# A change to a kernel

A Trainium2 kernel in Tile. Each change is traced through the code before it is run; then its result is given, and at the end why.

## The inputs

The reference program's inputs, by name, type and shape:

~~~text
x: float32 [2708, 128]
adj: float32 [2708, 2708]
L0_gnn_W: float32 [128, 128]
L0_gnn_b: float32 [128]
L1_gnn_Wq: float32 [1024, 128]
L1_gnn_Wk: float32 [1024, 128]
L1_gnn_Wv: float32 [1024, 128]
L1_gnn_Wo: float32 [128, 1024]
L2_gnn_W_n: float32 [128, 128]
L2_gnn_b_n: float32 [128]
L2_gnn_W_c: float32 [128, 128]
L2_gnn_b_c: float32 [128]
L2_gnn_gamma: float32 [128]
L2_gnn_beta: float32 [128]
L3_gnn_weight: float32 [128, 128]
L3_gnn_bias: float32 [128]
L3_gnn_w1: float32 [128, 256]
L3_gnn_b1: float32 [128]
~~~

## The kernel

This version passes the check below. Parts that the changes do not touch are left out, as marked.

~~~python
from contextlib import ExitStack
import concourse.bass as bass
import concourse.tile as tile
from concourse import mybir
from concourse.masks import make_identity
from concourse._compat import with_exitstack
FP = mybir.dt.float32
AF = mybir.ActivationFunctionType
ALU = mybir.AluOpType
AX = mybir.AxisListType
PSUM = bass.MemoryType.PSUM
DRAM = bass.MemoryType.DRAM
P = 128
BK = 512
HEAD = 8
GRP = 4
SLOT = 32
KS = 16
I32 = mybir.dt.int32
U32 = mybir.dt.uint32
FR = mybir.dt.float32r
MAX_LOGIT = 75
HI = -4096
def _cuts(n, w):
    return [(s, min(w, n - s)) for s in range(0, n, w)]
@with_exitstack
# ... lines 27 to 48 left out
):
    nc = tc.nc
    N, C = x.shape
    assert C == P
    HD = wq.shape[0]
    assert HD == C * HEAD
    KC = HD // P
    NG = C // GRP
    rows = _cuts(N, P)
    NT = len(rows)
    NF = N // P
    REM = N - NF * P
    cols = _cuts(N, BK)
    NC = len(cols)
    assert NC <= 6
    EPS = 1e-5
    const = ctx.enter_context(tc.tile_pool(name="const", bufs=1))
    keep = ctx.enter_context(tc.tile_pool(name="keep", bufs=1))
    dram = ctx.enter_context(tc.tile_pool(name="dram", bufs=1, space=DRAM))
    ident = const.tile([P, P], FP, name="ident")
    make_identity(nc, ident)
    ones = const.tile([P, P], FP, name="ones")
    nc.gpsimd.memset(ones, 1.0)
    eps = const.tile([P, 1], FP, name="eps")
    nc.gpsimd.memset(eps, EPS)
    x_sb = keep.tile([P, NT, C], FP, name="x_sb")
    deg = keep.tile([P, NT], FP, name="deg")
    nc.gpsimd.memset(deg, 1.0)
    adjT = dram.tile([N, N], FP, name="adjT")
    nbr = keep.tile([P, NT, KS], I32, name="nbr")
    nval = keep.tile([P, NT, KS], FP, name="nval")
    nc.gpsimd.memset(nval, 0.0)
    amin = keep.tile([P, NT], FP, name="amin")
    nc.gpsimd.memset(amin, 0.0)
    ovf = keep.tile([1, 1], I32, name="ovf")
    few = keep.tile([P, 1], FP, name="few")
    def neighbours(t, sz, a):
        nc.vector.tensor_reduce(amin[:sz, t : t + 1], a[:sz], axis=AX.X, op=ALU.min)
        yield
        for i in range(0, KS, 8):
            v = nval[:sz, t, i : i + 8]
            nc.vector.max(v, a[:sz])
            yield
            nc.vector.max_index(nbr[:sz, t, i : i + 8].bitcast(U32), v, a[:sz])
            yield
            if i + 8 < KS:
                nc.vector.match_replace(a[:sz], v, a[:sz], 0.0)
                yield
    def load_rows(eng, dst, src):
        if NF:
            eng.dma_start(dst[:, :NF], src[: NF * P].rearrange("(t p) c -> p t c", p=P))
        if REM:
            eng.dma_start(dst[:REM, NF], src[NF * P :])
    def store_rows(eng, dst, src):
        if NF:
            eng.dma_start(dst[: NF * P].rearrange("(t p) c -> p t c", p=P), src[:, :NF])
        if REM:
            eng.dma_start(dst[NF * P :], src[:REM, NF])
    load_rows(nc.sync, x_sb, x)
    def row_of(pool, src, name):
        r = pool.tile([1, src.shape[0]], FP, name=name)
        nc.sync.dma_start(r, src.rearrange("(o c) -> o c", o=1))
        return r
    def column_of(pool, src, name):
        r = pool.tile([src.shape[0], 1], FP, name=name)
        nc.sync.dma_start(r, src.rearrange("(c o) -> c o", o=1))
        return r
    def transposed(pool, work, ps, src, name):
        r, c = src.shape
        nr, ncc = r // P, c // P
        nat = work.tile([P, nr, c], FP, name=f"{name}_nat", tag="w_nat")
        nc.sync.dma_start(nat, src.rearrange("(t p) c -> p t c", p=P))
        dst = pool.tile([P, ncc, r], FP, name=name)
        for j in range(ncc):
            for i0, iw in _cuts(nr, 4):
                pt = ps.tile([P, BK], FP, name="w_ps", tag="tr")
# ... lines 125 to 130 left out
    def norm_relu(pool, ps, name):
        h = pool.tile([P, NT, C], FP, name=f"h_{name}")
        hT = pool.tile([C, N], FP, name=f"hT_{name}")
        mv = pool.tile([P, NT, 2], FP, name=f"mv_{name}")
        nc.gpsimd.memset(mv, 1.0)
        for t, (_, sz) in enumerate(rows):
            st = pool.tile([P, nc.vector.BN_STATS_DIM], FP, name="ln_st", tag="ln_st", bufs=3)
            nc.vector.bn_stats(st[:sz], x_sb[:sz, t])
            nc.vector.bn_aggr(mv[:sz, t], st[:sz])
        rstd = pool.tile([P, NT], FP, name=f"rstd_{name}")
        nc.scalar.activation(rstd, mv[:, :, 1], AF.Sqrt, bias=eps)
        nc.vector.reciprocal(rstd, rstd)
        for t, (_, sz) in enumerate(rows):
# ... lines 144 to 148 left out
        for t0, tw in _cuts(NT, 4):
            pt = ps.tile([P, BK], FP, name="ln_ps", tag="tr")
# ... lines 151 to 159 left out
    with ExitStack() as ph:
        lp = ph.enter_context(tc.tile_pool(name="l0", bufs=1))
        ap = ph.enter_context(tc.tile_pool(name="l0_adj", bufs=3))
        tp = ph.enter_context(tc.tile_pool(name="l0_adjT", bufs=3))
        ps = ph.enter_context(tc.tile_pool(name="l0_ps", bufs=4, space=PSUM))
        pm = ph.enter_context(tc.tile_pool(name="l0_pm", bufs=2, space=PSUM))
        w0_sb = lp.tile([C, C], FP, name="w0_sb")
        nc.sync.dma_start(w0_sb, w0)
        b0_sb = row_of(lp, b0, "b0_sb")
        for t, (r0, sz) in enumerate(rows):
            a = ap.tile([P, N], FP, name="a_nat")
            nc.sync.dma_start(a[:sz], adj[r0 : r0 + sz])
            nc.vector.reduce_sum(deg[:sz, t : t + 1], a[:sz], axis=AX.X)
            at = tp.tile([P, NT, P], FP, name="a_tr")
            for m0, mw in _cuts(NT, 4):
                pt = ps.tile([P, 4, P], FP, name="a_ps", tag="tr")
# ... lines 176 to 188 left out
        dinv = lp.tile([P, NT], FP, name="dinv")
# ... lines 190 to 192 left out
        fc = lp.tile([P, NT, C], FP, name="fc")
        for t, (r0, sz) in enumerate(rows):
            pf = pm.tile([P, C], FP, name="fc_ps", tag="mm")
# ... lines 196 to 198 left out
        for t, (r0, sz) in enumerate(rows):
            at = tp.tile([P, NT, P], FP, name="a_tr")
            load_rows(nc.sync, at[:, :, :sz], adjT[:, r0 : r0 + sz])
            po = pm.tile([P, C], FP, name="l0_o", tag="mm")
# ... lines 203 to 209 left out
    VW = HEAD + 1
    QKV = 3 * HEAD + 1
    q_at, k_at, v_at = (slice(i * HEAD, (i + 1) * HEAD) for i in range(3))
    qkv_c = dram.tile([P, N + 1, QKV], FP, name="qkv_c")
    o_c = dram.tile([P, N, HEAD], FP, name="o_c")
    KW = NF * P + P
    q_n = dram.tile([N, C, HEAD], FP, name="q_n")
    kv_n = dram.tile([N, C, 2 * HEAD], FP, name="kv_n")
    more_n = dram.tile([N, C, VW], FP, name="more_n")
    o_g = dram.tile([NG, P, GRP * NT * VW], FP, name="o_g")
    def runs(d, t0, n=P):
        sh, r = d * N % P, d * N // P + t0
        if sh + n <= P:
            return [(0, n, sh, r)]
        return [(0, P - sh, sh, r), (P - sh, n, 0, r + 1)]
    def from_heads(eng, dst, src, d, t0, nt, n=P):
        for p0, p1, c, r in runs(d, t0, n):
            eng.dma_start(dst[p0:p1], src[c : c + p1 - p0, r : r + nt])
    def to_heads(eng, dst, src, d, t0, nt, n=P):
        for p0, p1, c, r in runs(d, t0, n):
            eng.dma_start(dst[c : c + p1 - p0, r : r + nt], src[p0:p1])
    top = keep.tile([P, 4], FP, name="top")
    x1_d = dram.tile([N, C], FP, name="x1_d")
    store_rows(nc.sync, x1_d, x_sb)
    with ExitStack() as ph:
        lp = ph.enter_context(tc.tile_pool(name="l1p", bufs=1))
        wk_pool = ph.enter_context(tc.tile_pool(name="l1w", bufs=2))
        op = ph.enter_context(tc.tile_pool(name="l1o", bufs=2))
        ps = ph.enter_context(tc.tile_pool(name="l1p_ps", bufs=2, space=PSUM))
        pm = ph.enter_context(tc.tile_pool(name="l1p_pm", bufs=6, space=PSUM))
        def by_head(src, name, bound=None):
            nat = wk_pool.tile([P, KC, C], FP, name=f"{name}_nat", tag="w_nat")
            nc.sync.dma_start(nat, src.rearrange("(t p) c -> p t c", p=P))
            if bound is not None:
                sq = wk_pool.tile([P, KC, C], FP, name="sq")
                n2 = wk_pool.tile([P, KC], FP, name="n2")
# ... lines 246 to 248 left out
            dst = lp.tile([P, HEAD, C], FP, name=name)
            for i0, iw in _cuts(KC, 4):
                pt = ps.tile([P, BK], FP, name="w_ps", tag="tr")
# ... lines 252 to 263 left out
        _, hT = norm_relu(lp, ps, "1")
        zero = lp.tile([P, QKV], FP, name="zero")
        nc.gpsimd.memset(zero, 0.0)
        nc.sync.dma_start(qkv_c[:, N], zero)
        for c0, cw in cols:
            ot = op.tile([P, BK, QKV], FP, name="qkv")
            nc.gpsimd.memset(ot[:, :, 3 * HEAD :], 1.0)
            for i in range(3):
                for e in range(HEAD):
                    pq = pm.tile([P, BK], FP, name="qkv_ps", tag="mm")
# ... lines 274 to 283 left out
    def load_wo(lp, wk_pool, ps, tag):
        wo_nat = wk_pool.tile([P, HD], FP, name="wo_nat", tag=tag)
        nc.sync.dma_start(wo_nat, wo)
        wo_h = wo_nat.rearrange("p (c k) -> p k c", k=HEAD)
        woT = lp.tile([P, HEAD, C], FP, name="woT")
        for k0, kw in _cuts(HEAD, 4):
            pt = ps.tile([P, 4, C], FP, name="wo_ps", tag="tr")
            for k in range(kw):
                nc.tensor.transpose(pt[:, k], wo_h[:, k0 + k], ident)
            nc.vector.tensor_copy(woT[:, k0 : k0 + kw], pt[:, :kw])
        return woT
    def project_out(op, ps, woT, t):
        r0, sz = rows[t]
        o = op.tile([P, P, HEAD], FP, name="o_cr", tag="tmp")
# ... lines 298 to 301 left out
        po = ps.tile([P, C], FP, name="l1_o", tag="tr")
# ... lines 303 to 308 left out
    NB = -(-N // BK)
    BW = -(-N // NB // 2) * 2
    blocks = [min(b * BW, N - BW) for b in range(NB)]
    assert N % 2 == 0
    CH = 3
    with ExitStack() as ph:
        lp = ph.enter_context(tc.tile_pool(name="l1_c", bufs=1))
        knp = ph.enter_context(tc.tile_pool(name="l1_kn", bufs=1))
        kp = ph.enter_context(tc.tile_pool(name="l1_k", bufs=2))
        lg = ph.enter_context(tc.tile_pool(name="l1_lg", bufs=4))
        big = ph.enter_context(tc.tile_pool(name="l1_big", bufs=3))
        tm = ph.enter_context(tc.tile_pool(name="l1_tm", bufs=2))
        sm = ph.enter_context(tc.tile_pool(name="l1_sm", bufs=2))
        ps_l = ph.enter_context(tc.tile_pool(name="l1_psl", bufs=2, space=PSUM))
        ps_o = ph.enter_context(tc.tile_pool(name="l1_pso", bufs=1, space=PSUM))
        ps_t = ph.enter_context(tc.tile_pool(name="l1_pst", bufs=1, space=PSUM))
        LAG = 6
        cw = lp.tile([P, NT, KS], FP, name="c_w")
        HT = 12
        def split(raw, his, los):
            four = knp.tile([P, HT, GRP, 4, HEAD], FP, name="four")[:, : raw.shape[2]]
            f = [four[:, :, :, e].rearrange("p t i k -> p i t k") for e in range(4)]
            for e in his:
                nc.vector.tensor_scalar(
                    f[e].bitcast(I32), raw.bitcast(I32), HI, None, ALU.bitwise_and
                )
            for e in los:
                nc.gpsimd.tensor_tensor(f[e], raw, f[his[0]], ALU.subtract)
            return four
        def prepare(g, got):
            raw = kp.tile([P, GRP, NT, QKV], FP, name="raw")
            rest = kp.tile([P, GRP, SLOT], FP, name="v_rest")
# ... lines 341 to 354 left out
            kT = kp.tile([P, KW], FR, name="kT")
            qT = kp.tile([P, N], FR, name="qT")
            got.append((kT, qT, raw, rest))
            nc.gpsimd.memset(kT[:, NF * P :].bitcast(FP), 0.0)
            for at, his, los, dst in ((k_at, (0, 1), (2, 3), kT), (q_at, (0, 2), (1, 3), qT)):
                for m0, mw in _cuts(NT, 4):
# ... lines 361 to 364 left out
                    pt = ps_t.tile([P, BK], FP, name="f_ps", tag="tr")
# ... lines 366 to 382 left out
        def sums(g, oT):
            ro = lp.tile([P, NT, GRP, VW], FP, name="o_raw")
            for m0, mw in _cuts(NT, 4):
                pt = ps_t.tile([P, 4, GRP, SLOT], FP, name="o_ps", tag="tr")
# ... lines 387 to 402 left out
        def by_node(g):
            raw = big.tile([P, GRP, NT, QKV], FP, name="n_raw", tag="big")
            for i in range(GRP):
                from_heads(nc.sync, raw[:, i], qkv_c, g * GRP + i, 0, NT)
            yield "loaded"
            kv = lp.tile([P, NT, GRP, 2, HEAD], FP, name="n_kv", tag="n_kv")
            qn = lp.tile([P, NT, GRP, HEAD], FP, name="n_q")
            for dst, src in (
                (kv[:, :, :, 0], k_at),
                (kv[:, :, :, 1], v_at),
                (qn, q_at),
            ):
                nc.gpsimd.tensor_copy(dst, raw[:, :, :, src].rearrange("p i t k -> p t i k"))
                yield
            yield
            hs = slice(g * GRP, (g + 1) * GRP)
            store_rows(
                nc.sync,
                kv_n[:, hs].rearrange("n i k -> n (i k)"),
                kv.rearrange("p t i e k -> p t (i e k)"),
            )
            store_rows(
                nc.sync, q_n[:, hs].rearrange("n i k -> n (i k)"), qn.rearrange("p t i k -> p t (i k)")
            )
            yield
        def search(t):
            r0, sz = rows[t]
            a = big.tile([P, N], FP, name="an", tag="big")
            nc.sync.dma_start(a[:sz], adj[r0 : r0 + sz])
            yield "loaded"
            yield from neighbours(t, sz, a)
        def ahead(gens):
            gens = list(gens)
            next(gens[0])
            yield
            for a, b in zip(gens, gens[1:] + [None]):
                for n, _ in enumerate(a):
                    yield
                    if n == 0 and b is not None:
                        next(b)
                        yield
        S = 2
        def from_neighbours():
            nc.scalar.activation(cw, nval, AF.Exp, scale=2.0)
# ... lines 447 to 449 left out
            todo = [(t, s0) for t in range(NT) for s0 in range(0, KS, S)]
            qs, kvs, cs, accs = {}, {}, {}, {}
            def load(b):
                t, s0 = todo[b]
                r0, sz = rows[t]
                if s0 == 0:
                    qs[t] = tm.tile([P, C, HEAD], FP, name="c_q", tag="c_q")
                    nc.sync.dma_start(qs[t][:sz], q_n[r0 : r0 + sz])
                kvs[b] = big.tile([P, S, C, 2, HEAD], FP, name="c_kv", tag="big")
                for e in range(S):
                    nc.gpsimd.indirect_dma_start(
                        out=kvs[b][:sz, e].rearrange("p c e k -> p (c e k)"),
                        out_offset=None,
                        in_=kv_n.rearrange("n c k -> n (c k)"),
                        in_offset=bass.IndirectOffsetOnAxis(
                            ap=nbr[:sz, t, s0 + e : s0 + e + 1], axis=0
                        ),
                    )
            def logits(b):
                t, s0 = todo[b]
                sz = rows[t][1]
                cs[b] = sm.tile([P, S, C], FP, name="c_c")
                for e in range(S):
                    z = tm.tile([P, C, HEAD], FP, name="c_z", tag="tmp")
                    nc.vector.tensor_tensor(
                        z[:sz], kvs[b][:sz, e, :, 0], qs[t][:sz], ALU.mult
                    )
                    yield
                    nc.vector.reduce_sum(cs[b][:sz, e], z[:sz], axis=AX.X)
                    yield
            def values(b):
                t, s0 = todo[b]
                r0, sz = rows[t]
                c, kv = cs.pop(b), kvs.pop(b)
                if s0 == 0:
                    accs[t] = lp.tile([P, C, VW], FP, name="c_acc", tag="n_kv")
                    nc.gpsimd.memset(accs[t], 0.0)
                acc = accs[t]
                nc.vector.tensor_tensor(
                    c[:sz], c[:sz], cw[:sz, t, s0 : s0 + S, None].to_broadcast([sz, S, C]), ALU.mult
                )
                for e in range(S):
                    z = tm.tile([P, C, HEAD], FP, name="c_z", tag="tmp")
                    nc.vector.tensor_tensor(
                        z[:sz],
                        kv[:sz, e, :, 1],
                        c[:sz, e, :, None].to_broadcast([sz, C, HEAD]),
                        ALU.mult,
                    )
                    yield
                    nc.vector.tensor_tensor(
                        acc[:sz, :, :HEAD], acc[:sz, :, :HEAD], z[:sz], ALU.add
                    )
                    nc.vector.tensor_tensor(
                        acc[:sz, :, HEAD], acc[:sz, :, HEAD], c[:sz, e], ALU.add
                    )
                    yield
                if s0 + S == KS:
                    nc.sync.dma_start(more_n[r0 : r0 + sz], acc[:sz])
            load(0)
            yield
            for b in range(len(todo) + 1):
# ... lines 512 to 516 left out
                if b:
                    yield from values(b - 1)
                if b < len(todo):
                    sz = rows[todo[b][0]][1]
                    nc.scalar.activation(cs[b][:sz], cs[b][:sz], AF.Exp, scale=2.0)
        def normalise(g):
            w = GRP * VW
            ro = tm.tile([P, NT, GRP, VW], FP, name="r_raw", tag="tmp")
            co = tm.tile([P, NT, GRP, VW], FP, name="r_more", tag="c_q")
            flat = ro.rearrange("p t i k -> p (t i k)")
            nc.sync.dma_start(flat[:, : NF * w], o_g[g, :, : NF * w])
            if REM:
                nc.sync.dma_start(flat[:REM, NF * w :], o_g[g, :REM, NF * w :])
            hs = slice(g * GRP, (g + 1) * GRP)
            load_rows(
                nc.sync,
                co.rearrange("p t i k -> p t (i k)"),
                more_n[:, hs].rearrange("n i k -> n (i k)"),
            )
            yield
            yield
            yield
            rs = sm.tile([P, NT, GRP], FP, name="r_rs")
            on = lp.tile([P, GRP, NT, HEAD], FP, name="r_on")
            for t0, nt, sz in ((0, NF, P), (NF, 1, REM)):
                if not (nt and sz):
                    continue
                ts = slice(t0, t0 + nt)
                nc.vector.tensor_tensor(ro[:sz, ts], ro[:sz, ts], co[:sz, ts], ALU.add)
                nc.vector.reciprocal(rs[:sz, ts], ro[:sz, ts, :, HEAD])
                nc.vector.tensor_tensor(
                    on[:sz, :, ts].rearrange("p i t k -> p t i k"),
                    ro[:sz, ts, :, :HEAD],
                    rs[:sz, ts, :, None].to_broadcast([sz, nt, GRP, HEAD]),
                    ALU.mult,
                )
                for i in range(GRP):
                    to_heads(nc.sync, o_c, on[:sz, i, ts], g * GRP + i, t0, nt, sz)
                yield
        woT = load_wo(lp, big, ps_t, "big")
        def by_turns(a, b):
            gens = [a, b]
            while gens:
                for gen in list(gens):
                    try:
                        next(gen)
                        yield
                    except StopIteration:
                        gens.remove(gen)
        first = by_turns(
            ahead(search(t) for t in range(NT)), ahead(by_node(g) for g in range(NG))
        )
        beside = [(from_neighbours(), -1)]
        done = 0
        for t, (r0, sz) in enumerate(rows):
# ... lines 572 to 576 left out
        def step(gens, summed):
            while gens and gens[0][1] < summed:
                try:
                    next(gens[0][0])
                    return True
                except StopIteration:
                    gens.pop(0)
        def run(gen):
            for _ in gen:
                pass
        items = [(t, i) for t in range(NF) for i in range(GRP)] + ([(NF, 0)] if REM else [])
        last_t = items[-1][0]
        waiting = []
        def times_values(at_least):
            while len(waiting) > at_least:
# ... lines 592 to 595 left out
                if t == 0:
                    accs.append(ps_o.tile([P, BK], FP, name="acc"))
# ... lines 598 to 611 left out
                if t == last_t:
                    if b == 0:
                        oTs.append(kp.tile([P, N], FP, name="oT", bufs=1))
# ... lines 615 to 619 left out
        got, oTs, accs = [], [], []
        soon = []
        with tc.manual_schedule():
# ... lines 623 to 626 left out
            for n, (o, k) in enumerate(_cuts(len(stream), CH)):
                s = ps_l.tile([P, CH, BK], FP, name="sT")
                p = lg.tile([P, CH, BW], FP, name="p")
# ... lines 630 to 668 left out
    with ExitStack() as ph:
        gp = ph.enter_context(tc.tile_pool(name="l1g", bufs=1))
        gw = ph.enter_context(tc.tile_pool(name="l1g_w", bufs=2))
        g_l = ph.enter_context(tc.tile_pool(name="l1g_l", bufs=1, space=PSUM))
        g_t = ph.enter_context(tc.tile_pool(name="l1g_t", bufs=1, space=PSUM))
        g_o = ph.enter_context(tc.tile_pool(name="l1g_o", bufs=1, space=PSUM))
        q_f = dram.tile([N, P, HEAD], FP, name="q_f")
        k_f = dram.tile([N, P, HEAD], FP, name="k_f")
        v_f = dram.tile([N, P, VW], FP, name="v_f")
        o_f = dram.tile([N, P, HEAD], FP, name="o_f")
        nc.vector.tensor_reduce(
            top[:, 2:3], nval.rearrange("p t k -> p (t k)"), axis=AX.X, op=ALU.max
# ... lines 681 to 683 left out
        more_than = gp.tile([P, 1], FP, name="more_than")
        nc.vector.tensor_reduce(more_than, nval[:, :, KS - 1], axis=AX.X, op=ALU.max)
        nc.vector.tensor_tensor(top[:, 3:4], top[:, 3:4], more_than, ALU.max)
        pt = g_t.tile([P, BK], FP, name="g_tr", tag="tr")
        nc.tensor.transpose(pt[:4, :P], top, ident)
        t4 = gp.tile([4, 1], FP, name="top4")
        nc.vector.tensor_reduce(t4, pt[:4, :P], axis=AX.X, op=ALU.max)
        pt = g_t.tile([P, BK], FP, name="g_tr", tag="tr")
        nc.tensor.transpose(pt[:1, :4], t4, ident[:4, :4])
        bnd = gp.tile([1, 6], FP, name="bound")
# ... lines 694 to 704 left out
        pt = g_t.tile([P, BK], FP, name="g_tr", tag="tr")
# ... lines 706 to 708 left out
        flag = gp.tile([1, 2], I32, name="flag")
# ... lines 710 to 715 left out
        with tc.For_i(0, once):
            for r0, sz in rows:
                for at, dst in ((0, q_f), (HEAD, k_f), (2 * HEAD, v_f)):
                    b = gw.tile([P, P, dst.shape[2]], FP, name="bounce", tag="b")
# ... lines 720 to 723 left out
        def flat(src):
            return src.rearrange("r c h -> (r c) h")
        with tc.For_i(0, heads) as d:
            nat = []
            for src in (q_f, k_f, v_f):
                a = gp.tile([P, NT, src.shape[2]], FP, name=f"g_nat{len(nat)}")
# ... lines 730 to 733 left out
            kT = gp.tile([HEAD, N], FP, name="g_kT")
            for t, (r0, sz) in enumerate(rows):
                pt = g_t.tile([P, BK], FP, name="g_tr", tag="tr")
                nc.tensor.transpose(pt[:HEAD, :sz], k[:sz, t], ident[:sz, :sz])
                nc.vector.tensor_copy(kT[:, r0 : r0 + sz], pt[:HEAD, :sz])
            o = gp.tile([P, NT, HEAD], FP, name="g_o")
            for t, (r0, sz) in enumerate(rows):
                an = gw.tile([P, N], FP, name="g_adj")
                nc.sync.dma_start(an[:sz], adj[r0 : r0 + sz])
                pt = g_t.tile([P, BK], FP, name="g_tr", tag="tr")
                nc.tensor.transpose(pt[:HEAD, :sz], q[:sz, t], ident[:sz, :sz])
                qT = gw.tile([HEAD, P], FP, name="g_qT")
                nc.vector.tensor_copy(qT[:, :sz], pt[:HEAD, :sz])
                pl = g_l.tile([P, NC, BK], FP, name="g_l")
# ... lines 748 to 754 left out
                mx = gw.tile([P, 1], FP, name="g_mx")
# ... lines 756 to 758 left out
                po = g_o.tile([P, VW], FP, name="g_acc")
                for m, (m0, mz) in enumerate(rows):
                    pt = g_t.tile([P, BK], FP, name="g_tr", tag="tr")
# ... lines 762 to 764 left out
                    pT = gw.tile([P, P], FP, name="g_pT")
# ... lines 766 to 769 left out
                rs = gw.tile([P, 1], FP, name="g_rs")
# ... lines 771 to 773 left out
        with tc.For_i(0, once):
            for r0, sz in rows:
                b = gw.tile([P, P, HEAD], FP, name="bounce", tag="b")
# ... lines 777 to 783 left out
    with ExitStack() as ph:
        lp = ph.enter_context(tc.tile_pool(name="l2", bufs=1))
        wk_pool = ph.enter_context(tc.tile_pool(name="l2w", bufs=2))
        ap = ph.enter_context(tc.tile_pool(name="l2_adj", bufs=4))
        ps = ph.enter_context(tc.tile_pool(name="l2_ps", bufs=2, space=PSUM))
# ... lines 789 to 796 left out
        di = lp.tile([P, NT], FP, name="di")
# ... lines 798 to 800 left out
        diB = lp.tile([P, N], FP, name="diB")
        for t, (r0, sz) in enumerate(rows):
            dg = lp.tile([P, P], FP, name="dg", tag="dg", bufs=2)
            nc.vector.tensor_scalar_mul(dg[:sz, :sz], ident[:sz, :sz], di[:sz, t : t + 1])
            pd = ps.tile([P, BK], FP, name="d_ps", tag="tr")
            nc.tensor.matmul(pd[:, :sz], ones[:sz], dg[:sz, :sz], start=True, stop=True)
            nc.scalar.copy(diB[:, r0 : r0 + sz], pd[:, :sz])
        ag = lp.tile([C, N], FP, name="ag")
        with tc.tile_pool(name="l2_pa", bufs=1, space=PSUM) as pa:
            pg = pa.tile([C, NC, BK], FP, name="pg")
            for t, (r0, sz) in enumerate(rows):
                a = ap.tile([P, N], FP, name="a2")
# ... lines 813 to 822 left out
        y = lp.tile([C, N], FP, name="y2")
        st = lp.tile([C, NC, nc.vector.BN_STATS_DIM], FP, name="bn_st")
        for c, (c0, cw) in enumerate(cols):
            py = ps.tile([P, BK], FP, name="y_ps", tag="tr")
# ... lines 827 to 834 left out
        mv = lp.tile([C, 2], FP, name="bn_mv")
        nc.vector.bn_aggr(mv, st.rearrange("p c k -> p (c k)"))
        rstd = lp.tile([C, 1], FP, name="bn_rstd")
        nc.scalar.activation(rstd, mv[:, 1:2], AF.Sqrt, bias=eps)
        nc.vector.reciprocal(rstd, rstd)
        for c, (c0, cw) in enumerate(cols):
# ... lines 841 to 843 left out
            for t, (r0, sz) in enumerate(rows):
                if c0 <= r0 < c0 + cw:
                    pt = ps.tile([P, BK], FP, name="y_tr", tag="tr")
                    nc.tensor.transpose(pt[:sz, :C], y[:, r0 : r0 + sz], ident)
                    nc.vector.tensor_tensor(x_sb[:sz, t], x_sb[:sz, t], pt[:sz, :C], ALU.add)
    gate_d = dram.tile([N + 1, 2 * C], FP, name="gate_d")
    with ExitStack() as ph:
        lp = ph.enter_context(tc.tile_pool(name="l3", bufs=1))
        w3_sb = lp.tile([C, C], FP, name="w3_sb")
# ... lines 853 to 855 left out
        bn = lp.tile([P, NT, C], FP, name="bn")
        more = lp.tile([P, NT, C], FP, name="more")
        nc.gpsimd.memset(more, 0.0)
        with tc.tile_pool(name="l3w", bufs=1) as wk_pool, tc.tile_pool(
            name="l3_pw", bufs=4, space=PSUM
        ) as ps, tc.tile_pool(name="l3_tab", bufs=4) as tp:
            w1T = transposed(lp, wk_pool, ps, w1, "w1T")
            h, hT = norm_relu(lp, ps, "3")
            for t, (r0, sz) in enumerate(rows):
                pw = ps.tile([P, BK], FP, name="ab_ps", tag="tr")
# ... lines 866 to 875 left out
                g = tp.tile([P, 2, C], FP, name="tab")
# ... lines 877 to 880 left out
            z = tp.tile([1, 2 * C], FP, name="tab_z")
            nc.vector.memset(z, 0.0)
            nc.sync.dma_start(gate_d[N : N + 1], z)
        def gated(pool, t, sz, idx, val, k):
            g = pool.tile([P, k, 2 * C], FP, name="g")
            for i in range(k):
                nc.gpsimd.indirect_dma_start(
                    out=g[:sz, i],
                    out_offset=None,
                    in_=gate_d,
                    in_offset=bass.IndirectOffsetOnAxis(ap=idx[:sz, i : i + 1], axis=0),
                )
            z = pool.tile([P, k, C], FP, name="z")
            nc.vector.tensor_tensor(
                z[:sz], g[:sz, :, :C], bn[:sz, t][:, None].to_broadcast([sz, k, C]), ALU.add
            )
            nc.scalar.activation(z[:sz], z[:sz], AF.Sigmoid)
            c = pool.tile([P, k], FP, name="c")
            nc.vector.reduce_sum(c[:sz], z[:sz], axis=AX.X)
            nc.vector.tensor_tensor(c[:sz], c[:sz], val[:sz], ALU.mult)
            nc.vector.tensor_tensor(
                z[:sz], g[:sz, :, C:], c[:sz, :, None].to_broadcast([sz, k, C]), ALU.mult
            )
            return z
        nc.vector.tensor_scalar_mul(
            nval.rearrange("p t k -> p (t k)"), nval.rearrange("p t k -> p (t k)"), few
        )
        with tc.tile_pool(name="l3_more", bufs=2) as mp, tc.tile_pool(
            name="l3_once", bufs=1
        ) as m1, tc.tile_pool(name="l3_mps", bufs=1, space=PSUM) as ps:
            revj = m1.tile([P, N], FP, name="revj")
            last = m1.tile([P, NT], FP, name="last")
            count = m1.tile([P, NT], FP, name="count")
# ... lines 914 to 916 left out
            with tc.For_i(0, nc.values_load(ovf, min_val=0, max_val=1)):
                ri = mp.tile([P, N], I32, name="key")
                nc.gpsimd.iota(ri, pattern=[[-1, N]], base=N, channel_multiplier=0)
                nc.vector.tensor_copy(revj, ri)
                for t, (r0, sz) in enumerate(rows):
                    key = mp.tile([P, N], FP, name="key")
# ... lines 923 to 925 left out
            most = mp.tile([P, 1], FP, name="most")
            nc.vector.tensor_reduce(most, count, axis=AX.X, op=ALU.max)
            pt = ps.tile([P, BK], FP, name="most_ps")
            nc.tensor.transpose(pt[:1, :P], most, ident)
            n_f = mp.tile([1, 1], FP, name="n_f")
            nc.vector.tensor_reduce(n_f, pt[:1, :P], axis=AX.X, op=ALU.max)
            nc.vector.tensor_scalar_add(n_f, n_f, 7.0)
            n_i = mp.tile([1, 1], I32, name="n_i")
# ... lines 934 to 936 left out
            with tc.For_i(0, rounds):
                for t, (r0, sz) in enumerate(rows):
                    key = mp.tile([P, N], FP, name="key")
# ... lines 940 to 946 left out
                    m = mp.tile([P, 8], FP, name="key_m")
                    nc.vector.max(m[:sz], key[:sz])
                    nc.vector.tensor_copy(last[:sz, t : t + 1], m[:sz, 7:8])
                    f = mp.tile([P, 8], FP, name="col_f")
                    idx = mp.tile([P, 8], I32, name="idx")
                    ent = mp.tile([P, 8], I32, name="ent")
                    val = mp.tile([P, 8], FP, name="val")
                    nc.vector.tensor_scalar(f[:sz], m[:sz], -1.0, float(N), ALU.mult, ALU.add)
                    nc.vector.tensor_copy(idx[:sz], f[:sz])
                    row = mp.tile([P, 1], I32, name="row_i")
                    nc.gpsimd.iota(row, pattern=[[0, 1]], base=r0, channel_multiplier=1)
                    base = mp.tile([P, 1], FP, name="row_f")
# ... lines 959 to 973 left out
                    z = gated(mp, t, sz, idx, val, 8)
                    e = mp.tile([P, C], FP, name="extra")
# ... lines 976 to 979 left out
        gp = ph.enter_context(tc.tile_pool(name="l3_g", bufs=4))
        sm = ph.enter_context(tc.tile_pool(name="l3_sm", bufs=2))
        ps = ph.enter_context(tc.tile_pool(name="l3_ps", bufs=3, space=PSUM))
        pm = ph.enter_context(tc.tile_pool(name="l3_pm", bufs=3, space=PSUM))
        for t, (r0, sz) in enumerate(rows):
            z = gated(gp, t, sz, nbr[:, t], nval[:, t], KS)
            pu = ps.tile([C, P], FP, name="sup_ps")
            for i in range(KS):
                nc.tensor.matmul(
                    pu[:, :sz], z[:sz, i], ident[:sz, :sz], start=i == 0, stop=False
                )
            nc.tensor.matmul(pu[:, :sz], more[:sz, t], ident[:sz, :sz], start=False, stop=True)
            su = sm.tile([C, P], FP, name="sup")
            nc.scalar.copy(su[:, :sz], pu[:, :sz])
            po = pm.tile([P, C], FP, name="l3_o")
            nc.tensor.matmul(po[:sz], su[:, :sz], w3_sb, start=True, stop=False)
            nc.tensor.matmul(po[:sz], ones[0:1, :sz], b3_sb, start=False, stop=True)
            ot = sm.tile([P, C], FP, name="o3")
            nc.vector.tensor_tensor(ot[:sz], x_sb[:sz, t], po[:sz], ALU.add)
            nc.sync.dma_start(out[r0 : r0 + sz], ot[:sz])
_INS = [
# ... lines 1001 to 1004 left out
def kernel(**inputs):
# ... lines 1006 to 1012 left out
    for name in _INS:
        a = _np.ascontiguousarray(inputs[name])
        arrays[f"in_{name}_dram"] = a
        args.append(
            nc.dram_tensor(
# ... lines 1018 to 1020 left out
    args.append(
        nc.dram_tensor("out_0_dram", inputs["x"].shape, FP, kind="ExternalOutput").ap()
# ... lines 1023 to 1028 left out
~~~

## The check

Each version is built for the chip and then run in the instruction-level simulator with its race detector on. The run must end, and the outputs must be finite and agree with the reference within bounds. A version can fail by a data race, a semaphore race, a deadlock, NaN or inf, wrong values, a read of memory that it has not written, or a refusal by the build. The simulator fills memory that was never written with NaN and refuses most reads of bytes that still belong to an earlier tile. Tile gives a tile its slot at its first write; tiles of one tag take their slots in the order in which the code first writes them, while other ready work may be reordered; a deadlock over slots is found when the kernel is built. The race detector takes semaphore waits and drains, with what follows from them, as order. Queue order serves between TensorE's matmuls and transposes, except in the row-tile case below; on another engine it does not order a compute instruction's write after an earlier compute instruction's read, whatever the distance. It also counts as data races, when nothing orders them, two engines on one PSUM bank and 32-partition quadrant, reads included; two matmuls from different row tiles of one tiling mode into one bank and quadrant; and two Pool instructions in which different Q7 cores both read or both write the same 16 partitions, the cores being counted from each operand's start partition. A wait on an engine's compute instruction covers its earlier compute instructions. Most reads of SBUF or PSUM bytes last written under another tensor's name are refused, padding included.

## Change 1, to the kernel above

~~~diff
--- before.py
+++ after.py
@@ -16,6 +16,7 @@
 GRP = 4
 SLOT = 32
 KS = 16
+ROOM = (16, 9, 8, 7, 7, 7, 6, 6, 6, 5, 5, 5, 5, 4, 4, 4, 4, 3, 3, 3, 2, 2)
 I32 = mybir.dt.int32
 U32 = mybir.dt.uint32
 FR = mybir.dt.float32r
@@ -61,6 +62,7 @@
     cols = _cuts(N, BK)
     NC = len(cols)
     assert NC <= 6
+    assert NT == len(ROOM)
     EPS = 1e-5
     const = ctx.enter_context(tc.tile_pool(name="const", bufs=1))
     keep = ctx.enter_context(tc.tile_pool(name="keep", bufs=1))
@@ -75,9 +77,19 @@
     deg = keep.tile([P, NT], FP, name="deg")
     nc.gpsimd.memset(deg, 1.0)
     adjT = dram.tile([N, N], FP, name="adjT")
-    nbr = keep.tile([P, NT, KS], I32, name="nbr")
-    nval = keep.tile([P, NT, KS], FP, name="nval")
-    nc.gpsimd.memset(nval, 0.0)
+    REC = 2 * KS + 1
+    rec = keep.tile([P, NT, REC], I32, name="rec")
+    nc.gpsimd.memset(rec.bitcast(FP), 0.0)
+    nbr = rec[:, :, :KS]
+    nval = rec.bitcast(FP)[:, :, KS : 2 * KS]
+    for t, (r0, _) in enumerate(rows):
+        nc.gpsimd.iota(rec[:, t, 2 * KS :], pattern=[[0, 1]], base=r0, channel_multiplier=1)
+    srt = keep.tile([P, NT, REC], I32, name="srt")
+    nc.gpsimd.memset(srt.bitcast(FP), 0.0)
+    s_nbr, s_row = srt[:, :, :KS], srt[:, :, 2 * KS :]
+    s_val = srt.bitcast(FP)[:, :, KS : 2 * KS]
+    list_d = dram.tile([N, REC], I32, name="list_d")
+    full = keep.tile([P, 1], FP, name="full")
     amin = keep.tile([P, NT], FP, name="amin")
     nc.gpsimd.memset(amin, 0.0)
     ovf = keep.tile([1, 1], I32, name="ovf")
@@ -441,35 +453,112 @@
                     if n == 0 and b is not None:
                         next(b)
                         yield
+        def in_order():
+            B = KS + 1
+            cnt = sm.tile([P, NT], FP, name="s_cnt")
+            on = lp.tile([P, NT, KS], FP, name="s_on", tag="r_on")
+            nc.vector.tensor_scalar(on, nval, 0.0, None, ALU.is_gt)
+            nc.vector.reduce_sum(cnt, on, axis=AX.X)
+            ki = tm.tile([P, B, NT], I32, name="s_ki", tag="tmp")
+            nc.gpsimd.iota(ki, pattern=[[-1, B], [0, NT]], base=KS, channel_multiplier=0)
+            ui = tm.tile([P, P], I32, name="s_ui", tag="c_q")
+            nc.gpsimd.iota(ui, pattern=[[1, P]], base=0, channel_multiplier=-1)
+            yield
+            up = tm.tile([P, P], FP, name="s_up", tag="c_q")
+            nc.vector.tensor_copy(up, ui)
+            nc.vector.tensor_scalar(up, up, 0.0, None, ALU.is_gt)
+            is_in = tm.tile([P, B, NT], FP, name="s_in", tag="tmp")
+            nc.vector.tensor_copy(is_in, ki)
+            nc.vector.tensor_tensor(
+                is_in, is_in, cnt[:, None].to_broadcast([P, B, NT]), ALU.is_equal
+            )
+            flat_in = is_in.rearrange("p b t -> p (b t)")
+            yield
+            W = B * NT
+            pt = ps_t.tile([P, BK], FP, name="s_tot", tag="tr")
+            nc.tensor.matmul(pt[:, :W], ones, flat_in, start=True, stop=True)
+            acc = [big.tile([P, W], FP, name=f"s_acc{i}", tag="big") for i in range(2)]
+            nc.vector.memset(acc[0][:, :1], 0.0)
+            nc.vector.tensor_copy(acc[0][:, 1:], pt[:, : W - 1])
+            pt = ps_t.tile([P, BK], FP, name="s_pre", tag="tr")
+            nc.tensor.matmul(pt[:, :W], up, flat_in, start=True, stop=True)
+            pre = big.tile([P, W], FP, name="s_before", tag="big")
+            nc.vector.tensor_copy(pre, pt[:, :W])
+            yield
+            a, b = acc
+            w = 1
+            while w < W:
+                nc.vector.tensor_copy(b[:, :w], a[:, :w])
+                nc.vector.tensor_tensor(b[:, w:], a[:, w:], a[:, : W - w], ALU.add)
+                a, b = b, a
+                w *= 2
+                yield
+            nc.vector.tensor_tensor(a, a, pre, ALU.add)
+            nc.vector.tensor_tensor(a, a, flat_in, ALU.mult)
+            place = sm.tile([P, NT], FP, name="s_place")
+            nc.vector.reduce_sum(
+                place, a.rearrange("p (b t) -> p t b", t=NT), axis=AX.X
+            )
+            at = sm.tile([P, NT], I32, name="s_at")
+            nc.vector.tensor_copy(at, place)
+            yield
+            for t, (_, sz) in enumerate(rows):
+                nc.gpsimd.indirect_dma_start(
+                    out=list_d,
+                    out_offset=bass.IndirectOffsetOnAxis(ap=at[:sz, t : t + 1], axis=0),
+                    in_=rec[:sz, t],
+                    in_offset=None,
+                )
+                if t % 2:
+                    yield
+            load_rows(nc.sync, srt, list_d)
+            for _ in range(4):
+                yield
+            over = lp.tile([P, NT, KS], FP, name="s_over", tag="r_on")
+            nc.gpsimd.memset(over, 0.0)
+            for t, room in enumerate(ROOM):
+                c0 = min(room, KS - 1)
+                nc.gpsimd.tensor_copy(over[:, t, c0:], s_val[:, t, c0:])
+            yield
+            nc.vector.tensor_reduce(
+                full, over.rearrange("p t k -> p (t k)"), axis=AX.X, op=ALU.max
+            )
+            yield
         S = 2
         def from_neighbours():
-            nc.scalar.activation(cw, nval, AF.Exp, scale=2.0)
+            nc.scalar.activation(cw, s_val, AF.Exp, scale=2.0)
             yield
             yield
             nc.vector.tensor_scalar_add(cw, cw, -1.0)
-            todo = [(t, s0) for t in range(NT) for s0 in range(0, KS, S)]
+            todo = [(t, s0, w) for t in range(NT) for s0, w in _cuts(ROOM[t], S)]
             qs, kvs, cs, accs = {}, {}, {}, {}
+            done = []
             def load(b):
-                t, s0 = todo[b]
+                t, s0, w = todo[b]
                 r0, sz = rows[t]
                 if s0 == 0:
                     qs[t] = tm.tile([P, C, HEAD], FP, name="c_q", tag="c_q")
-                    nc.sync.dma_start(qs[t][:sz], q_n[r0 : r0 + sz])
+                    nc.gpsimd.indirect_dma_start(
+                        out=qs[t][:sz].rearrange("p c k -> p (c k)"),
+                        out_offset=None,
+                        in_=q_n.rearrange("n c k -> n (c k)"),
+                        in_offset=bass.IndirectOffsetOnAxis(ap=s_row[:sz, t], axis=0),
+                    )
                 kvs[b] = big.tile([P, S, C, 2, HEAD], FP, name="c_kv", tag="big")
-                for e in range(S):
+                for e in range(w):
                     nc.gpsimd.indirect_dma_start(
                         out=kvs[b][:sz, e].rearrange("p c e k -> p (c e k)"),
                         out_offset=None,
                         in_=kv_n.rearrange("n c k -> n (c k)"),
                         in_offset=bass.IndirectOffsetOnAxis(
-                            ap=nbr[:sz, t, s0 + e : s0 + e + 1], axis=0
+                            ap=s_nbr[:sz, t, s0 + e : s0 + e + 1], axis=0
                         ),
                     )
             def logits(b):
-                t, s0 = todo[b]
+                t, s0, w = todo[b]
                 sz = rows[t][1]
                 cs[b] = sm.tile([P, S, C], FP, name="c_c")
-                for e in range(S):
+                for e in range(w):
                     z = tm.tile([P, C, HEAD], FP, name="c_z", tag="tmp")
                     nc.vector.tensor_tensor(
                         z[:sz], kvs[b][:sz, e, :, 0], qs[t][:sz], ALU.mult
@@ -478,18 +567,23 @@
                     nc.vector.reduce_sum(cs[b][:sz, e], z[:sz], axis=AX.X)
                     yield
             def values(b):
-                t, s0 = todo[b]
+                t, s0, w = todo[b]
                 r0, sz = rows[t]
                 c, kv = cs.pop(b), kvs.pop(b)
                 if s0 == 0:
                     accs[t] = lp.tile([P, C, VW], FP, name="c_acc", tag="n_kv")
-                    nc.gpsimd.memset(accs[t], 0.0)
                 acc = accs[t]
                 nc.vector.tensor_tensor(
-                    c[:sz], c[:sz], cw[:sz, t, s0 : s0 + S, None].to_broadcast([sz, S, C]), ALU.mult
+                    c[:sz, :w],
+                    c[:sz, :w],
+                    cw[:sz, t, s0 : s0 + w, None].to_broadcast([sz, w, C]),
+                    ALU.mult,
                 )
-                for e in range(S):
-                    z = tm.tile([P, C, HEAD], FP, name="c_z", tag="tmp")
+                for e in range(w):
+                    first = s0 + e == 0
+                    z = acc[:, :, :HEAD]
+                    if not first:
+                        z = tm.tile([P, C, HEAD], FP, name="c_z", tag="tmp")
                     nc.vector.tensor_tensor(
                         z[:sz],
                         kv[:sz, e, :, 1],
@@ -497,6 +591,9 @@
                         ALU.mult,
                     )
                     yield
+                    if first:
+                        nc.vector.tensor_copy(acc[:sz, :, HEAD], c[:sz, e])
+                        continue
                     nc.vector.tensor_tensor(
                         acc[:sz, :, :HEAD], acc[:sz, :, :HEAD], z[:sz], ALU.add
                     )
@@ -504,8 +601,18 @@
                         acc[:sz, :, HEAD], acc[:sz, :, HEAD], c[:sz, e], ALU.add
                     )
                     yield
-                if s0 + S == KS:
-                    nc.sync.dma_start(more_n[r0 : r0 + sz], acc[:sz])
+                if s0 + w == ROOM[t]:
+                    done.append(t)
+            def store():
+                while done:
+                    t = done.pop()
+                    sz = rows[t][1]
+                    nc.gpsimd.indirect_dma_start(
+                        out=more_n.rearrange("n c k -> n (c k)"),
+                        out_offset=bass.IndirectOffsetOnAxis(ap=s_row[:sz, t], axis=0),
+                        in_=accs.pop(t)[:sz].rearrange("p c k -> p (c k)"),
+                        in_offset=None,
+                    )
             load(0)
             yield
             for b in range(len(todo) + 1):
@@ -514,11 +621,16 @@
                     yield
                 if b < len(todo):
                     yield from logits(b)
+                store()
                 if b:
                     yield from values(b - 1)
                 if b < len(todo):
-                    sz = rows[todo[b][0]][1]
-                    nc.scalar.activation(cs[b][:sz], cs[b][:sz], AF.Exp, scale=2.0)
+                    t, _, w = todo[b]
+                    sz = rows[t][1]
+                    nc.scalar.activation(cs[b][:sz, :w], cs[b][:sz, :w], AF.Exp, scale=2.0)
+            store()
+            yield
+            yield
         def normalise(g):
             w = GRP * VW
             ro = tm.tile([P, NT, GRP, VW], FP, name="r_raw", tag="tmp")
@@ -566,7 +678,7 @@
         first = by_turns(
             ahead(search(t) for t in range(NT)), ahead(by_node(g) for g in range(NG))
         )
-        beside = [(from_neighbours(), -1)]
+        beside = [(in_order(), -1), (from_neighbours(), -1)]
         done = 0
         for t, (r0, sz) in enumerate(rows):
             need = min((((r0 + sz) * P - 1) // N) // GRP, NG - 1)
@@ -677,13 +789,11 @@
         v_f = dram.tile([N, P, VW], FP, name="v_f")
         o_f = dram.tile([N, P, HEAD], FP, name="o_f")
         nc.vector.tensor_reduce(
-            top[:, 2:3], nval.rearrange("p t k -> p (t k)"), axis=AX.X, op=ALU.max
+            top[:, 2:3], nval, axis=AX.XY, op=ALU.max
         )
         nc.vector.tensor_reduce(top[:, 3:4], amin, axis=AX.X, op=ALU.min)
         nc.vector.tensor_scalar_mul(top[:, 3:4], top[:, 3:4], -1.0)
-        more_than = gp.tile([P, 1], FP, name="more_than")
-        nc.vector.tensor_reduce(more_than, nval[:, :, KS - 1], axis=AX.X, op=ALU.max)
-        nc.vector.tensor_tensor(top[:, 3:4], top[:, 3:4], more_than, ALU.max)
+        nc.vector.tensor_tensor(top[:, 3:4], top[:, 3:4], full, ALU.max)
         pt = g_t.tile([P, BK], FP, name="g_tr", tag="tr")
         nc.tensor.transpose(pt[:4, :P], top, ident)
         t4 = gp.tile([4, 1], FP, name="top4")
@@ -847,6 +957,7 @@
                     nc.tensor.transpose(pt[:sz, :C], y[:, r0 : r0 + sz], ident)
                     nc.vector.tensor_tensor(x_sb[:sz, t], x_sb[:sz, t], pt[:sz, :C], ALU.add)
     gate_d = dram.tile([N + 1, 2 * C], FP, name="gate_d")
+    own_d = dram.tile([N, 2 * C], FP, name="own_d")
     with ExitStack() as ph:
         lp = ph.enter_context(tc.tile_pool(name="l3", bufs=1))
         w3_sb = lp.tile([C, C], FP, name="w3_sb")
@@ -881,8 +992,8 @@
             z = tp.tile([1, 2 * C], FP, name="tab_z")
             nc.vector.memset(z, 0.0)
             nc.sync.dma_start(gate_d[N : N + 1], z)
-        def gated(pool, t, sz, idx, val, k):
-            g = pool.tile([P, k, 2 * C], FP, name="g")
+        def gated(pool, own, sz, idx, val, k):
+            g = pool.tile([P, KS, 2 * C], FP, name="g")[:, :k]
             for i in range(k):
                 nc.gpsimd.indirect_dma_start(
                     out=g[:sz, i],
@@ -890,21 +1001,19 @@
                     in_=gate_d,
                     in_offset=bass.IndirectOffsetOnAxis(ap=idx[:sz, i : i + 1], axis=0),
                 )
-            z = pool.tile([P, k, C], FP, name="z")
+            z = pool.tile([P, KS, C], FP, name="z")[:, :k]
             nc.vector.tensor_tensor(
-                z[:sz], g[:sz, :, :C], bn[:sz, t][:, None].to_broadcast([sz, k, C]), ALU.add
+                z[:sz], g[:sz, :, :C], own[:sz, None].to_broadcast([sz, k, C]), ALU.add
             )
             nc.scalar.activation(z[:sz], z[:sz], AF.Sigmoid)
-            c = pool.tile([P, k], FP, name="c")
+            c = pool.tile([P, KS], FP, name="c")[:, :k]
             nc.vector.reduce_sum(c[:sz], z[:sz], axis=AX.X)
             nc.vector.tensor_tensor(c[:sz], c[:sz], val[:sz], ALU.mult)
             nc.vector.tensor_tensor(
                 z[:sz], g[:sz, :, C:], c[:sz, :, None].to_broadcast([sz, k, C]), ALU.mult
             )
             return z
-        nc.vector.tensor_scalar_mul(
-            nval.rearrange("p t k -> p (t k)"), nval.rearrange("p t k -> p (t k)"), few
-        )
+        nc.vector.tensor_scalar_mul(s_val, s_val, few)
         with tc.tile_pool(name="l3_more", bufs=2) as mp, tc.tile_pool(
             name="l3_once", bufs=1
         ) as m1, tc.tile_pool(name="l3_mps", bufs=1, space=PSUM) as ps:
@@ -925,7 +1034,7 @@
                     nc.vector.reduce_sum(count[:sz, t : t + 1], key[:sz], axis=AX.X)
             most = mp.tile([P, 1], FP, name="most")
             nc.vector.tensor_reduce(most, count, axis=AX.X, op=ALU.max)
-            pt = ps.tile([P, BK], FP, name="most_ps")
+            pt = ps.tile([P, BK], FP, name="most_ps", tag="most_ps")
             nc.tensor.transpose(pt[:1, :P], most, ident)
             n_f = mp.tile([1, 1], FP, name="n_f")
             nc.vector.tensor_reduce(n_f, pt[:1, :P], axis=AX.X, op=ALU.max)
@@ -971,32 +1080,62 @@
                         )
                     nc.vector.tensor_scalar(m[:sz], m[:sz], 0.0, None, ALU.is_gt)
                     nc.vector.tensor_tensor(val[:sz], val[:sz], m[:sz], ALU.mult)
-                    z = gated(mp, t, sz, idx, val, 8)
+                    z = gated(mp, bn[:, t], sz, idx, val, 8)
                     e = mp.tile([P, C], FP, name="extra")
                     nc.vector.reduce_sum(
                         e[:sz], z[:sz].rearrange("p k c -> p c k"), axis=AX.X
                     )
                     nc.vector.tensor_tensor(more[:sz, t], more[:sz, t], e[:sz], ALU.add)
+            with tc.For_i(0, nc.values_load(ovf, min_val=0, max_val=1)):
+                for t, (r0, sz) in enumerate(rows):
+                    pt = ps.tile([P, BK], FP, name="more_ps", tag="most_ps")
+                    nc.tensor.transpose(pt[:, :sz], more[:sz, t], ident[:sz, :sz])
+                    mT = mp.tile([C, P], FP, name="more_T")
+                    nc.vector.tensor_copy(mT[:, :sz], pt[:, :sz])
+                    pt = ps.tile([P, BK], FP, name="more_ps", tag="most_ps")
+                    nc.tensor.matmul(pt[:sz, :C], mT[:, :sz], w3_sb, start=True, stop=True)
+                    nc.vector.tensor_tensor(x_sb[:sz, t], x_sb[:sz, t], pt[:sz, :C], ALU.add)
+        store_rows(nc.sync, own_d[:, :C], bn)
+        store_rows(nc.sync, own_d[:, C:], x_sb)
         gp = ph.enter_context(tc.tile_pool(name="l3_g", bufs=4))
+        ready = []
+        def scatter():
+            t, ot = ready.pop(0)
+            sz = rows[t][1]
+            nc.gpsimd.indirect_dma_start(
+                out=out,
+                out_offset=bass.IndirectOffsetOnAxis(ap=s_row[:sz, t], axis=0),
+                in_=ot[:sz],
+                in_offset=None,
+            )
         sm = ph.enter_context(tc.tile_pool(name="l3_sm", bufs=2))
         ps = ph.enter_context(tc.tile_pool(name="l3_ps", bufs=3, space=PSUM))
         pm = ph.enter_context(tc.tile_pool(name="l3_pm", bufs=3, space=PSUM))
-        for t, (r0, sz) in enumerate(rows):
-            z = gated(gp, t, sz, nbr[:, t], nval[:, t], KS)
+        for t, (_, sz) in enumerate(rows):
+            row = bass.IndirectOffsetOnAxis(ap=s_row[:sz, t], axis=0)
+            own = gp.tile([P, 2 * C], FP, name="own")
+            nc.gpsimd.indirect_dma_start(
+                out=own[:sz], out_offset=None, in_=own_d, in_offset=row
+            )
+            k = ROOM[t]
+            z = gated(gp, own[:, :C], sz, s_nbr[:, t], s_val[:, t, :k], k)
             pu = ps.tile([C, P], FP, name="sup_ps")
-            for i in range(KS):
+            for i in range(k):
                 nc.tensor.matmul(
-                    pu[:, :sz], z[:sz, i], ident[:sz, :sz], start=i == 0, stop=False
+                    pu[:, :sz], z[:sz, i], ident[:sz, :sz], start=i == 0, stop=i == k - 1
                 )
-            nc.tensor.matmul(pu[:, :sz], more[:sz, t], ident[:sz, :sz], start=False, stop=True)
             su = sm.tile([C, P], FP, name="sup")
             nc.scalar.copy(su[:, :sz], pu[:, :sz])
             po = pm.tile([P, C], FP, name="l3_o")
             nc.tensor.matmul(po[:sz], su[:, :sz], w3_sb, start=True, stop=False)
             nc.tensor.matmul(po[:sz], ones[0:1, :sz], b3_sb, start=False, stop=True)
-            ot = sm.tile([P, C], FP, name="o3")
-            nc.vector.tensor_tensor(ot[:sz], x_sb[:sz, t], po[:sz], ALU.add)
-            nc.sync.dma_start(out[r0 : r0 + sz], ot[:sz])
+            ot = gp.tile([P, C], FP, name="o3")
+            nc.vector.tensor_tensor(ot[:sz], own[:sz, C:], po[:sz], ALU.add)
+            ready.append((t, ot))
+            if t >= 2:
+                scatter()
+        scatter()
+        scatter()
 _INS = [
     "x", "adj", "L0_gnn_W", "L0_gnn_b", "L1_gnn_Wq", "L1_gnn_Wk", "L1_gnn_Wv", "L1_gnn_Wo",
     "L2_gnn_W_n", "L2_gnn_b_n", "L2_gnn_W_c", "L2_gnn_b_c", "L2_gnn_gamma", "L2_gnn_beta",
~~~

### Trace

1. The diff, hunk by hunk.
- `ROOM` is a tuple of per-tile list widths, and `assert NT == len(ROOM)` is added.
- `nbr` and `nval` become views of `rec` [P, NT, 33] I32, with a row id in column 32. `srt`, `list_d` and `full` are new.
- `in_order()` is new. It uses pool `tm` tags "tmp" and "c_q", `big` tag "big", `lp` tag "r_on", three `sm` tiles, and `ps_t` tag "tr".
- `from_neighbours` reads `s_val`, `s_nbr` and `s_row`. It gathers q by row, takes variable width w, starts the accumulator without a memset, and scatters to `more_n`.
- `beside` gains `in_order()` in front.
- `top` now reads `nval` with axis XY, and `full`.
- `own_d` is new, `gated` takes `own`, and its tiles are KS wide and sliced to k.
- `more` goes through w3 into `x_sb` inside a `For_i`.
- The last loop gathers `own`, uses k = ROOM[t], and scatters to `out`.

2. Shapes. ROOM holds 1+1+1+3+3+4+4+3+2 = 22 entries, so NT = 22 and N lies in 2689..2816. NC = 6 agrees. N = 2708 is used as an example: NF = 21, REM = 20. W = 17*22 = 374 fits `BK` = 512, one bank.

3. Initial bytes. `memset(rec.bitcast(FP), 0.0)` covers all partitions. The iota then writes column 32 with r0 + p, both on Pool, both starting at partition 0, and Tile orders the write after write. `max_index` writes `nbr[...].bitcast(U32)`, same element size. `nc.vector.max` writes the float view. Does the partial tile leave unwritten bytes? No, the memset covers them.

4. The sort. `on` = nval > 0 and `cnt` is its sum, 0..16. `ki` holds 16-b, so `is_in[p,b,t]` is one exactly where b = 16-cnt. `ones` as lhsT gives column totals in every partition. `up[p,j]` = 1 where j > p, so as lhsT it gives the sum over k < m, the rank within the column. Contraction and orientation agree.
Scan: acc0[0] = 0 and acc0[1:] = totals[:373]. With w = 1, 2, ..., 256 (nine trips) `b[:w]=a[:w]` and `b[w:]=a[w:]+a[:W-w]`, source and target being separate tiles. The result is the exclusive prefix. Multiplication by `flat_in` and a sum over b leaves one place per (p,t). All values are below 2^24, so the conversion to int is exact.

5. Do padding rows take places among real ones? Partitions 20..127 of t = 21 have cnt 0, hence b = 16, column 373, the last. Their rank follows partitions 0..19. Real rows get 0..2707 exactly once, and padding gets 2708 and up, never used because `at[:sz, t:t+1]` stops at 20. The Trainium skill's DMA page warns that scatter indices must be unique within one DMA; they are, and across DMAs too. Every row of `list_d` is written before `load_rows(nc.sync, srt, list_d)`, whose dependency Tile tracks on a dram tile.

6. Slots of "big" (3). First writes run acc0 (memset), pre (copy), acc1 (first scan trip). All three are live together and exactly fill the tag. Could a search tile still hold one? Both the old `cw` and the new `cnt` read every `nval`, so the searches precede them. The search and by_node readers do not depend on this code. `load(0)` comes after the generator has ended, and the last readers of acc and pre are earlier in order. No cycle.

7. "tmp" (2): ki, is_in. "c_q" (2): ui, up. Next users come afterwards. "r_on": `on` dies at the reduce, `over` at `full`, and normalise follows. Whether the default tag equals the name only decides one extra small slot.

8. "tr" in `ps_t` has one slot. s_tot is written and copied, then s_pre is written and copied, with no yield between. Could another generator hold "tr" over a yield while this one is stepped under `manual_schedule`? The bodies of prepare and sums are left out, as are the lines that step them (623-626, 630-668). The parts shown hold no pt over a visible yield, so this remains an uncertainty, not a finding.

9. Space in the layer 1 phase. lp 1408+5632+2816+3168+2816+4096 = 19936; four 6144; kp 2*(8800+512+11264+10832) = 62816; oT 10832; p 4*5424 = 21696; big 3*16384 = 49152; tm 16384; sm 2*(1024+352+3*96) = 3328. Sum 190288. keep: x_sb 11264, rec and srt 2*2912, small tiles about 350. const about 1056. The total is near 208800 of about 212,800 (about 208 KiB). Hidden tiles may exist, so the margin of about 4 KB is not certain. An extra "on" slot of 1408 would still fit.

10. from_neighbours. ROOM[1] = 9 gives cuts (0,2)...(8,1). In the last, w = 1: one gather, one product, and `cs[b][:sz,:w]` in the exp. Nothing reads the second half. For the first entry, z is `acc[:, :, :HEAD]` and the product writes it. `tensor_copy(acc[:sz,:,HEAD], c[:sz,e])` writes the ninth column, so the scatter reads only written bytes.
Accumulator slot "n_kv" has one buffer: t is put in `done` at iteration b. `store()` at b+1 precedes `values(b)`, which writes the next accumulator. At the end `store()` runs after the loop. The inner names `done` and `first` are locals. Lines 512-516 are left out; they must call load, whose argument is unchanged.

11. Values. Rows narrower than their width have s_val 0, cw = 0, no contribution, and valid indices. A row wider than its room leaves s_val[:, t, room:] positive, which `over` catches. For t = 0, c0 = 15 keeps the old conservative test. `full` enters `top`, hence the flag, and the fallback works from `adj`. `more_n` is scattered by original row id, and normalise reads it by row in the old layout.

12. Layer 3. `s_val *= few` replaces the scaling of `nval`. On overflow the lists give zero and `more` holds everything. `more` @ w3 is then added to `x_sb`: the transpose yields [C, sz], and lhsT mT with rhs w3 gives [sz, C]. Without overflow `more` is zero, so dropping its matmul is exact. `more_ps` and `most_ps` share one slot, each tile read before the next is written. `own_d` is filled in both halves for all N rows after those additions.

13. Final loop. For t = 21, k = 2, the flags are i = 0 start and i = 1 stop. Each ROOM is at least 2. `s_val[:, t, :k]` matches c[:sz]. Scatters run t-2 behind, t = 21 scatters 19, and the two after it scatter 20 and 21, so every row of `out` is written. `o3` has four buffers against three live. VectorE reads one PSUM operand, which is legal. Writes to `out` touch unique rows, so an overlap between two scatters is not real.

14. Gated tiles in `mp` double: 2*(16384+8192) with key 2*10832, far from the limit beside bn, more and x_sb. The `gp` tiles total about 105 KB, also fine.

15. Weighing. No certain fault was found. The riskiest new access is the scatter to `list_d` and the read back through `srt`, closed by unique places (step 5) and `load_rows(nc.sync, srt, list_d)` on a tracked tile. What remains is space in layer 1 and a "tr" slot held by an unseen generator. The forecast is a pass.

Verdict before the run: it passes the check (chance of passing: 73 in 100).

### Result

The version passed the check. It also gave the right result on a Trainium2 chip.

## Why change 1 passed

A near version deadlocked:

~~~text
DeadlockException: Deadlock detected!
Tile f_ps_10615 (needed by I-10616, InstMatmult from kernel.py::380) is waiting for a slot of tag 'tr' of pool 'l1_pst' (bufs=1); all of that tag's slots are held by s_pre_10515.
If the tiles on a line above must be live at the same time, raise bufs= for their tag or give some of them another tag.
  line 1161, in kernel: with _tile.TileContext(nc) as tc:
~~~

From that version to this one:

~~~diff
--- before.py
+++ after.py
@@ -483,4 +483,6 @@
             pt = ps_t.tile([P, BK], FP, name="s_pre", tag="tr")
             nc.tensor.matmul(pt[:, :W], up, flat_in, start=True, stop=True)
+            pre = big.tile([P, W], FP, name="s_before", tag="big")
+            nc.vector.tensor_copy(pre, pt[:, :W])
             yield
             a, b = acc
@@ -492,5 +494,5 @@
                 w *= 2
                 yield
-            nc.vector.tensor_tensor(a, a, pt[:, :W], ALU.add)
+            nc.vector.tensor_tensor(a, a, pre, ALU.add)
             nc.vector.tensor_tensor(a, a, flat_in, ALU.mult)
             place = sm.tile([P, NT], FP, name="s_place")
~~~

`in_order()` borrows `ps_t` tag "tr", which has `bufs=1` and also serves `f_ps` in `prepare` and `o_ps` in `sums`. The generator runs a step at a time beside that work, under `tc.manual_schedule()`, so a tile of this tag must have its last reader before the next `yield`.

`s_tot` is read by `nc.vector.tensor_copy(acc[0][:, 1:], pt[:, : W - 1])` before `s_pre` is written. `s_pre` is read by `nc.vector.tensor_copy(pre, pt[:, :W])`, and only then does the generator yield. `pre` lies in SBUF tag "big", whose three slots hold exactly `s_acc0`, `s_acc1` and `s_before`.

The near version lacked that copy. Its only reader of `s_pre` was `nc.vector.tensor_tensor(a, a, pt[:, :W], ALU.add)`, after a yield and nine scan trips that each yield. The message names the pair: `f_ps_10615`, needed by a matmult, waits for "tr", held by `s_pre_10515`. Likely a step of `prepare` was emitted between those yields, so its tile waited for a release that depended on an add placed later. The stepping lines are left out. The slot rule comes from the check text and the message.

The trace in hindsight. Step 8 decided it. It noted that both PSUM tiles are written and copied "with no yield between", which is the property the near version broke for `s_pre`. It left open whether another generator keeps "tr" over a yield; the pass settles that for this build.

Step 15 ranks the scatter to `list_d` as the riskiest access; the near run shows how narrow the "tr" slot was, though step 15 does list it as remaining.

The pass also settles the layer 1 space doubt of step 9, whose sum of 190288 recounts. Steps 8 and 10 leaned on left-out stepping and load lines, and step 11 on the left-out lines that build the flag from `top`.

To carry over. When a generator that is interleaved with others under a manual schedule takes a tile from a tag with one slot that those others also use, check that the tile's last reader stands before the next `yield`, and that any copy made for this fits the tag it moves to.
